# A change to a kernel

A Trainium2 kernel in raw Bass. Each change is traced through the code before it is run; then its result is given, and at the end why.

## The inputs

From the reference program:

~~~python
kernel_name = 'mk_adaln_d1_jaxref_r8_d071d9'
_drawn_inputs = setup_inputs
def setup_inputs(seed: int=0):
    np.random.seed(seed)
    _w = jnp.asarray
    def _L0_attn_setup():
        import jax, jax.numpy as jnp
        import numpy as np
        BLOCK_H = 32
        BLOCK_W = 32
        N_FEAT = 512
        K_FEAT = 512
        key = jax.random.key(seed)
        k1, k2, k3 = jax.random.split(key, 3)
        data = jax.random.normal(k1, (4, 128, K_FEAT), dtype=jnp.float32)
        weight = jax.random.normal(k2, (N_FEAT, K_FEAT), dtype=jnp.float32) * 0.02
        nb, kb = (N_FEAT // BLOCK_H, K_FEAT // BLOCK_W)
        block_pattern = jax.random.randint(k3, (nb, kb), 0, 2, dtype=jnp.int32)
        mask = jnp.repeat(jnp.repeat(block_pattern, BLOCK_H, axis=0), BLOCK_W, axis=1)
        return {'data': data, 'weight': weight, 'mask': mask}
    _L0_attn_in = _L0_attn_setup()
    def _L0_ffn_setup():
        import jax, jax.numpy as jnp
        import numpy as np
        HIDDEN = 512
        INTER = 1376
        SPARSITY = 0.5
        def _ternary_weight(key, out_dim, in_dim, sparsity):
            k_mask, k_sign = jax.random.split(key)
            nonzero = jax.random.bernoulli(k_mask, 1.0 - sparsity, (out_dim, in_dim))
            sign = jnp.where(jax.random.bernoulli(k_sign, 0.5, (out_dim, in_dim)), 1.0, -1.0)
            return (nonzero * sign).astype(jnp.float32)
        key = jax.random.key(seed)
        kx, kg, ku, kd, ksg, ksu, ksd = jax.random.split(key, 7)
        x = jax.random.normal(kx, (4, 256, HIDDEN), dtype=jnp.float32)
        Wg = _ternary_weight(kg, INTER, HIDDEN, SPARSITY)
        Wu = _ternary_weight(ku, INTER, HIDDEN, SPARSITY)
        Wd = _ternary_weight(kd, HIDDEN, INTER, SPARSITY)
        ag = jax.random.uniform(ksg, (INTER,), dtype=jnp.float32, minval=0.5, maxval=1.5) / np.sqrt(HIDDEN)
        au = jax.random.uniform(ksu, (INTER,), dtype=jnp.float32, minval=0.5, maxval=1.5) / np.sqrt(HIDDEN)
        ad = jax.random.uniform(ksd, (HIDDEN,), dtype=jnp.float32, minval=0.5, maxval=1.5) / np.sqrt(INTER)
        return {'x': x, 'Wg': Wg, 'Wu': Wu, 'Wd': Wd, 'ag': ag, 'au': au, 'ad': ad}
    _L0_ffn_in = _L0_ffn_setup()
    _L0_c = _w((lambda *s: np.random.randn(*s).astype(np.float32) * 0.05)(2, 512))
    _L0_wmod = _w((lambda *s: np.random.randn(*s).astype(np.float32) * 0.05)(512, 6 * 512) * 512 ** (-0.5))
    _d = {'L0_attn_data': _L0_attn_in['data'], 'L0_attn_weight': _L0_attn_in['weight'], 'L0_attn_mask': _L0_attn_in['mask'], 'L0_ffn_Wg': _L0_ffn_in['Wg'], 'L0_ffn_Wu': _L0_ffn_in['Wu'], 'L0_ffn_Wd': _L0_ffn_in['Wd'], 'L0_ffn_ag': _L0_ffn_in['ag'], 'L0_ffn_au': _L0_ffn_in['au'], 'L0_ffn_ad': _L0_ffn_in['ad'], 'L0_c': _L0_c, 'L0_wmod': _L0_wmod}
    _x0 = _d['L0_attn_data']
    _d['L0_attn_data'] = jax.random.normal(jax.random.fold_in(jax.random.key(seed), 1), (2, 512, 512), dtype=_x0.dtype)
    del _x0
    return _d
def setup_inputs(seed=0):
    import zlib
    import numpy as np
    out = dict(_drawn_inputs(seed))
    spreads = {}
    factors = {'L0_ffn_ag': 3.044, 'L0_ffn_au': 3.55, 'L0_ffn_ad': 3.581}
    for name, (base, spread) in spreads.items():
        noise = np.random.default_rng([zlib.crc32(name.encode()), seed]).standard_normal(out[name].shape)
        drawn = base * np.exp(spread * noise) if base else spread * noise
        out[name] = jnp.asarray(drawn.astype(out[name].dtype))
    for name, factor in factors.items():
        out[name] = (out[name] * factor).astype(out[name].dtype)
    return out
~~~

## The kernel

This version passes the check below. Parts that the changes do not touch are left out, as marked.

~~~python
from contextlib import ExitStack
import concourse.bass as bass
from concourse import mybir
F32 = mybir.dt.float32
F32R = mybir.dt.float32r
I32 = mybir.dt.int32
U16 = mybir.dt.uint16
U8 = mybir.dt.uint8
ALU = mybir.AluOpType
ACT = mybir.ActivationFunctionType
AX_X = mybir.AxisListType.X
P = 128
D = 512
KT = D // P
NB = 2
TT = 4
SEQ = TT * P
F = 1376
C = -(-F // P)
FT = F - (C - 1) * P
BLK = 32
NBLK = D // BLK
EPS = 1e-5
GATE_MIN = 0.25
STEPS = NB * C
LAG = 2
CHECKS_AT = {0: 1, 1: 2, 2: 2, 3: 2, 4: 1}
GROUPS = [(0, 3), (3, 6), (6, C)]
GROUP_OF = [g for g, (a, b) in enumerate(GROUPS) for _ in range(a, b)]
def gu_bank(s, u):
    return (2 * s + u + 2) % 3
def adaln_block(nc, x, att_w, att_mask, cond, mod_ln1, mod_ln2, mod_gate, w_gu, w_gu_tail, w_down,
                scales, scales_tail, down_scale, out):
    with ExitStack() as ctx:
        def sb(name, shape, dt=F32):
            return ctx.enter_context(nc.sbuf_tensor(name, shape, dt))
        def sem(name):
            return ctx.enter_context(nc.semaphore(name))
        xt = sb("xt", [P, NB * TT, D])
        xn = sb("xn", [P, TT, D])
        ht = sb("ht", [P, NB, KT, 2, SEQ], F32R)
        hbuf = sb("hbuf", [P, 2, SEQ])
        awork = sb("awork", [P, KT, D])
        maskt = sb("maskt", [P, KT, D], I32)
        wsplit = sb("wsplit", [P, KT * 2, D], F32R)
        modw = sb("modw", [P, 3, KT, D])
        rows = sb("rows", [P, 3, D])
        wffn = sb("wffn", [P, C, 3 * D])
# ... lines 49 to 57 left out
        ident = sb("ident", [P, P])
# ... lines 59 to 76 left out
        def raw_gu(c, u, k):
            return wffn[:, c, (u * KT + k) * P:(u * KT + k + 1) * P]
        def raw_d(c):
            return wffn[:, c, 2 * D:3 * D]
        def whi_d(s):
            return wsplit[:, 6 + s % 3, :] if s % 3 < 2 else whi_d2[:, :]
        bank = [ctx.enter_context(nc.psum_tensor(f"bank{i}", [P, D], F32)) for i in range(8)]
# ... lines 84 to 88 left out
        d_ln2 = [sem(f"d_ln2_{k}") for k in range(2)]
# ... lines 90 to 95 left out
        ident_z = sem("ident_z")
        ident_ok = sem("ident_ok")
        consts_ok = sem("consts_ok")
        sel_ok = sem("sel_ok")
        silu_c = sem("silu_c")
        rows_done = sem("rows_done")
        rows_copied = sem("rows_copied")
        cols_done = sem("cols_done")
        modc_ok = sem("modc_ok")
        gate_s = sem("gate_s")
        gate_a = sem("gate_a")
# ... lines 107 to 114 left out
        w_hi = sem("w_hi")
        w_lo = sem("w_lo")
        bn_done = sem("bn_done")
        stats_ok = sem("stats_ok")
        veps_ok = sem("veps_ok")
        rstd_ok = sem("rstd_ok")
        xn_ok = sem("xn_ok")
        xt_done = sem("xt_done")
        h_ok = sem("h_ok")
        h_hi = sem("h_hi")
        h_lo = sem("h_lo")
        att_done = sem("att_done")
        att_read = sem("att_read")
        x1_ok = sem("x1_ok")
        checked = sem("checked")
        flagv_ok = sem("flagv_ok")
        flag_done = sem("flag_done")
        flag_ok = sem("flag_ok")
        wgu_hi = sem("wgu_hi")
        wd_hi = sem("wd_hi")
        gate_mm = sem("gate_mm")
        up_mm = sem("up_mm")
        silu_ok = sem("silu_ok")
        inner_ok = sem("inner_ok")
        in_hi = sem("in_hi")
        in_lo = sem("in_lo")
        down_mm = sem("down_mm")
        acc_mm = sem("acc_mm")
        acc_read = sem("acc_read")
        out_ok = sem("out_ok")
        def wait_down(eng, s):
            if s % C == C - 1:
                eng.wait_ge(acc_mm, TT * (s // C + 1))
            else:
                eng.wait_ge(down_mm, s - s // C + 1)
        block = ctx.enter_context(nc.Block())
        @block.sync
        def _(sp):
            sp.dma_start(condt[:, :, :], cond).then_inc(d_cond, 16)
            for t in range(TT):
                sp.dma_start(xt[:, t, :], x[t * P:(t + 1) * P, :]).then_inc(d_x[t], 16)
            def load_att(k):
                sp.dma_start(maskt[:, k, :], att_mask[k * P:(k + 1) * P, :]).then_inc(d_mask[k], 16)
                sp.dma_start(modw[:, k // 2, 2 * (k % 2):2 * (k % 2) + 2, :], mod_ln1[k])\
                  .then_inc(d_ln1[k], 16)
                sp.dma_start(awork[:, k, :], att_w[k * P:(k + 1) * P, :]).then_inc(d_att[k], 16)
            def load_x(t):
                sp.dma_start(xt[:, t, :], x[t * P:(t + 1) * P, :]).then_inc(d_x[t], 16)
            for k in range(KT - 1):
                load_att(k)
            load_x(TT)
            load_x(TT + 1)
            load_att(KT - 1)
            load_x(TT + 2)
            load_x(TT + 3)
            sp.dma_start(modw[:, 2, :, :], mod_gate[0]).then_inc(d_gate[0], 16)
            for h in range(2):
                sp.wait_ge(rows_done, 2 * h + 2)
                sp.dma_start(modw[:, h, :, :], mod_ln2[h]).then_inc(d_ln2[h], 16)
            for c in range(C):
                if c < C - 1:
                    sp.dma_start(wffn[:, c, 0:2 * D], w_gu[c]).then_inc(d_ffn[c], 16)
                    sp.dma_start(raw_d(c), w_down[c * P:(c + 1) * P, :]).then_inc(d_ffn[c], 16)
                else:
                    sp.wait_ge(tail_zero, 1)
                    sp.dma_start(wffn[:, c, 0:2 * D].rearrange("p (n i) -> p n i", i=P)[:, :, 0:FT],
                                 w_gu_tail).then_inc(d_ffn[c], 16)
                    sp.dma_start(wffn[0:FT, c, 2 * D:3 * D], w_down[c * P:F, :])\
                      .then_inc(d_ffn[c], 16)
                if c == 4:
                    sp.wait_ge(rows_done, KT + 1)
                    sp.dma_start(modw[:, 2, :, :], mod_gate[1]).then_inc(d_gate[1], 16)
            for n in range(NB * TT):
                sp.wait_ge(out_ok, n + 1)
                sp.dma_start(out[n * P:(n + 1) * P, :], xt[:, n, :]).then_inc(d_out, 16)
            sp.wait_ge(d_out, 16 * NB * TT)
        @block.gpsimd
        def _(pool):
            pool.memset(ident[:, :], 0.0).then_inc(ident_z, 1)
            pool.memset(mhalf[:, :], -0.5).then_inc(ident_z, 1)
            pool.wait_ge(ident_z, 2)
            pool.affine_select(out=ident[:, :], in_=ident[:, :], compare_op=ALU.not_equal, fill=1.0,
                               base=0, pattern=[[-1, P]], channel_multiplier=1).then_inc(ident_ok, 1)
            def inverse_deviation(q):
                pool.wait_ge(stats_ok, TT * (q + 1))
                pool.tensor_scalar(veps[:, q, :], mv[:, q, :, 1], EPS, None, ALU.add)\
                    .then_inc(veps_ok, 1)
                pool.wait_ge(veps_ok, q + 1)
                pool.tensor_tensor(rstd[:, q, :], veps[:, q, :], mhalf[:, :], ALU.pow)\
                    .then_inc(rstd_ok, 1)
            def mask_weights(k):
                pool.wait_ge(d_att[k], 16)
                pool.wait_ge(keep_ok, k + 1)
                w = awork[:, k, :].rearrange("p (b i) -> p b i", i=BLK)
                pool.tensor_tensor(w, w, keep[:, k, :].unsqueeze(2).to_broadcast([P, NBLK, BLK]),
                                   ALU.mult).then_inc(masked, 1)
                pool.wait_ge(masked, k + 1)
                pool.wait_ge(w_hi, k + 1)
                pool.tensor_tensor(wsplit[:, 2 * k + 1, :], awork[:, k, :],
                                   wsplit[:, 2 * k, :].bitcast(F32), ALU.subtract).then_inc(w_lo, 1)
            def add_to_x(b, t):
                n = b * TT + t
                pool.wait_ge(att_read, n + 1)
                pool.tensor_tensor(xt[:, n, :], xt[:, n, :], xn[:, t, :], ALU.add).then_inc(x1_ok, 1)
            inverse_deviation(0)
            for k in range(KT):
                mask_weights(k)
            inverse_deviation(1)
            for b in range(NB):
                for t in range(TT):
                    add_to_x(b, t)
                inverse_deviation(2 + b)
            for t in range(TT):
                pool.wait_ge(acc_read, t + 1)
                pool.tensor_tensor(xt[:, t, :], xt[:, t, :], xn[:, t, :], ALU.add)\
                    .then_inc(out_ok, 1)
        @block.scalar
        def _(act):
            act.dma_start(scal[:, 0:C - 1, :], scales).then_inc(d_small, 16)
            act.dma_start(adc[:, :], down_scale).then_inc(d_small, 16)
            act.wait_ge(zeroed, 2)
# ... lines 236 to 239 left out
            ROWS_BANK = [6, 6, 6, 6, 6, 2, 2, 3]
            ROWS_SLOT = [0, 1, 0, 1, 2, 0, 1, 2]
            ROWS_LAST = {2: 0, 3: 1, 5: 2, 6: 3, 7: 4}
            def copy_rows(n):
                w = D // 2 if n < KT else D
                act.wait_ge(rows_done, n + 1)
                if n in ROWS_LAST:
                    act.wait_ge(cols_done, ROWS_LAST[n] + 1)
                act.activation(rows[:, ROWS_SLOT[n], 0:w], bank[ROWS_BANK[n]][:, 0:w], ACT.Copy)\
                   .then_inc(rows_copied, 1)
            def copy_gate(n, src):
                act.wait_ge(gate_done, n + 1)
                act.wait_ge(msum_ok, KT)
                act.activation(gates[:, n, :], src[:, :], ACT.Copy).then_inc(gate_ok, 1)
            def modulate(n):
                q, k = divmod(n, KT)
                layer, b = divmod(q, NB)
                act.wait_ge(xt_done, n + 1)
                act.wait_ge(modc_ok, k + 1 if layer == 0 else KT + 1 + k // 2)
                if n >= 2:
                    act.wait_ge(h_lo, n - 1)
                src = bank[4 + n % 2] if q < 2 else bank[n % 2] if q == 2 else bank[3]
                act.activation(hbuf[:, n % 2, :], src[:, :], ACT.Identity,
                               bias=modc[:, layer, k, 2 + b:3 + b],
                               scale=modc[:, layer, k, b:b + 1]).then_inc(h_ok, 1)
            def round_att(k):
                act.wait_ge(masked, k + 1)
                act.activation(wsplit[:, 2 * k, :], awork[:, k, :], ACT.Copy).then_inc(w_hi, 1)
            def check_chunk(c):
                act.wait_ge(d_ffn[c], 32)
                if c == C - 1:
                    act.wait_ge(tail_zero, 1)
                if c:
                    act.wait_ge(checked, c)
                low = wffn[:, c, :].bitcast(U16).rearrange("p (n h) -> p n h", h=2)[:, :, 0]
                act.activation(junk[:, :], low, ACT.Copy, accum_out=chk[:, c:c + 1])\
                   .then_inc(checked, 1)
            def round_gu(s):
                act.wait_ge(d_ffn[s % C], 32)
                if s >= 2:
                    act.wait_ge(up_mm, s - 1)
                act.activation(whi_gu[:, s % 2, :], wffn[:, s % C, 0:2 * D], ACT.Copy)\
                   .then_inc(wgu_hi, 1)
            def round_d(s):
                if s >= 3:
                    wait_down(act, s - 3)
                act.activation(whi_d(s), raw_d(s % C), ACT.Copy).then_inc(wd_hi, 1)
            for k in range(KT):
                copy_rows(k)
                round_att(k)
                modulate(k)
            modulate(4)
            copy_rows(4)
            modulate(5)
            copy_gate(0, bank[6])
            copy_gate(1, bank[7])
            modulate(6)
            modulate(7)
            check_at = iter(range(C))
            copy_rows(5)
            copy_rows(6)
            for _ in range(GROUPS[0][1]):
                check_chunk(next(check_at))
            round_gu(0)
            for n in range(8, 12):
                modulate(n)
            for s in range(STEPS):
                if s + 1 < STEPS:
                    round_gu(s + 1)
                act.wait_ge(gate_mm, s + 1)
                if s == 0:
                    act.wait_ge(d_small, 48)
# ... lines 312 to 315 left out
                round_d(s)
                for _ in range(CHECKS_AT.get(s, 0)):
                    c = next(check_at, None)
                    if c is not None:
                        check_chunk(c)
                if s == 3:
                    copy_rows(7)
# ... lines 323 to 326 left out
                if 6 <= s < 10:
                    modulate(6 + s)
        @block.vector
        def _(dve):
# ... lines 331 to 341 left out
            dve.memset(wffn[:, C - 1, :], 0.0).then_inc(tail_zero, 1)
            dve.wait_ge(ident_ok, 1)
            dve.tensor_reduce(sel[:, :], ident[:, :].rearrange("p (j r) -> p r j", r=BLK)[:, 0:NB, :],
                              AX_X, ALU.add).then_inc(sel_ok, 1)
            def stats(q, t):
                n = q * TT + t
                if q < 2:
                    dve.wait_ge(d_x[n], 16)
                else:
                    dve.wait_ge(x1_ok, n - NB * TT + 1)
                dve.bn_stats(bns[:, q, t, :], xt[:, n % (NB * TT), :]).then_inc(bn_done, 1)
                dve.wait_ge(bn_done, n + 1)
                dve.bn_aggr(mv[:, q, t, :], bns[:, q, t, :]).then_inc(stats_ok, 1)
            def normalise(q):
                dve.wait_ge(rstd_ok, q + 1)
                dve.wait_ge(stats_ok, TT * (q + 1))
                if q:
                    dve.wait_ge(xt_done, TT * q)
                if q >= 2:
                    dve.wait_ge(x1_ok, TT * (q - 1))
                for t in range(TT):
                    dve.tensor_scalar(xn[:, t, :], xt[:, q % NB * TT + t, :], mv[:, q, t, 0:1],
                                      rstd[:, q, t:t + 1], ALU.subtract, ALU.mult).then_inc(xn_ok, 1)
            def sum_mask(k):
                dve.wait_ge(d_mask[k], 16)
                dve.tensor_reduce(msum[:, k, :], maskt[:, k, :].rearrange("p (b i) -> p b i", i=BLK),
                                  AX_X, ALU.add).then_inc(msum_ok, 1)
            def keep_blocks(k):
                dve.wait_ge(blk_done, k + 1)
                dve.tensor_scalar(keep[:, k, :], bank[7][:, 0:NBLK], 0.0, None, ALU.is_gt)\
                   .then_inc(keep_ok, 1)
            def mod_columns(n):
                dve.wait_ge(cols_done, n + 1 if n < KT else n + 2)
                dve.wait_ge(consts_ok, 6)
                if n < KT:
                    dve.tensor_tensor(modc[:, 0, n, :], bank[7][:, 0:4], oneplus[:, 0:4], ALU.add)\
                       .then_inc(modc_ok, 1)
                else:
                    k = 2 * (n - KT)
                    dve.tensor_tensor(modc[:, 1, k:k + 2, :],
                                      bank[3][:, 0:8].rearrange("p (k v) -> p k v", v=4),
                                      oneplus[:, :].rearrange("p (k v) -> p k v", v=4), ALU.add)\
                       .then_inc(modc_ok, 1)
            def split(n):
                q, k = divmod(n, KT)
                b = q % NB
                dve.wait_ge(h_ok, n + 1)
                if q >= 2:
                    dve.wait_ge(att_done, TT * (b + 1))
                dve.tensor_copy(ht[:, b, k, 0, :], hbuf[:, n % 2, :]).then_inc(h_hi, 1)
                dve.wait_ge(h_hi, n + 1)
                dve.tensor_tensor(ht[:, b, k, 1, :], hbuf[:, n % 2, :],
                                  ht[:, b, k, 0, :].bitcast(F32), ALU.subtract).then_inc(h_lo, 1)
            def guard_gate(layer, src):
                dve.wait_ge(cols_done, (KT if layer == 0 else 2 * KT - 1) + 1)
                g = src[:, 0:KT * NB].rearrange("p (k b) -> p k b", b=NB)
                half_sign, gate = gscr[:, layer, :, :], gcol[:, layer, :, :]
                dve.tensor_scalar(half_sign, g, 0.0, 0.5, ALU.is_ge, ALU.subtract)\
                   .then_inc(gate_s, 1)
                dve.wait_ge(gate_s, layer + 1)
                dve.scalar_tensor_tensor(gate, half_sign, 2.0, g, ALU.mult, ALU.mult)\
                   .then_inc(gate_a, 1)
                dve.wait_ge(gate_a, layer + 1)
                dve.scalar_tensor_tensor(gate, gate, GATE_MIN, half_sign, ALU.max, ALU.mult)\
                   .then_inc(gate_m, 1)
                if layer == 1:
                    dve.wait_ge(gate_m, 2)
                    dve.wait_ge(d_small, 48)
                    dve.tensor_tensor(gate, gate, adc[:, :].unsqueeze(2).to_broadcast([P, KT, NB]),
                                      ALU.mult).then_inc(gcol_ok, 1)
            def gate_linear(b, t):
                n = b * TT + t
                dve.wait_ge(att_done, n + 1)
                dve.wait_ge(gate_ok, b + 1)
                dve.wait_ge(xt_done, TT * NB + TT * b)
                if b:
                    dve.wait_ge(x1_ok, TT)
                dve.scalar_tensor_tensor(xn[:, t, :], bank[4 * b + t][:, :], 2.0, gates[:, b, :],
                                         ALU.mult, ALU.mult).then_inc(att_read, 1)
            def flag_vector(g):
                a, z = GROUPS[g]
                dve.wait_ge(checked, z)
                dve.tensor_reduce(flagv[:, g:g + 1], chk[:, a:z], AX_X, ALU.max)\
                   .then_inc(flagv_ok, 1)
            def read_flag(g):
                dve.wait_ge(flag_done, g + 1)
                dve.tensor_scalar(flags[0:1, g:g + 1], bank[3][0:1, 0:1], 0.0, None, ALU.is_gt)\
                   .then_inc(flag_ok, 1)
            def ffn_inner(s):
# ... lines 431 to 445 left out
                dve.wait_ge(in_hi, s + 1)
                dve.tensor_tensor(lo, inner[:, s % 2, :], hi.bitcast(F32), ALU.subtract)\
                   .then_inc(in_lo, 1)
            def gate_ffn(b, t):
                n = b * TT + t
                dve.wait_ge(acc_mm, n + 1)
                dve.wait_ge(gate_ok, NB + b + 1)
                dve.wait_ge(xt_done, 4 * TT)
                if b:
                    dve.wait_ge(out_ok, TT)
                dve.scalar_tensor_tensor(xn[:, t, :], bank[4 + t][:, :], 2.0, gates[:, 2 + b, :],
                                         ALU.mult, ALU.mult).then_inc(acc_read, 1)
            for t in range(TT):
                stats(0, t)
            sum_mask(0)
            keep_blocks(0)
            normalise(0)
            mod_columns(0)
            sum_mask(1)
            keep_blocks(1)
            split(0)
            sum_mask(2)
            mod_columns(1)
            keep_blocks(2)
            split(1)
            stats(1, 0)
            sum_mask(3)
            mod_columns(2)
            keep_blocks(3)
            stats(1, 1)
            split(2)
            mod_columns(3)
            stats(1, 2)
            stats(1, 3)
            split(3)
            normalise(1)
            guard_gate(0, bank[7])
            split(4)
            split(5)
            gate_linear(0, 0)
            gate_linear(0, 1)
            gate_linear(0, 2)
            gate_linear(0, 3)
            split(6)
            stats(2, 0)
            stats(2, 1)
            split(7)
            stats(2, 2)
            stats(2, 3)
            mod_columns(4)
            mod_columns(5)
            normalise(2)
            flag_vector(0)
            read_flag(0)
            for n in range(8, 12):
                split(n)
            for s in range(STEPS):
                if s == 0:
                    for t in range(TT):
                        gate_linear(1, t)
                if s == 2:
                    read_flag(1)
# ... lines 508 to 510 left out
                if s == 0:
                    stats(3, 0)
                    stats(3, 1)
                if s == 1:
                    stats(3, 2)
                    stats(3, 3)
                    flag_vector(1)
                if s == 2:
                    normalise(3)
                if s == 4:
                    flag_vector(2)
                    guard_gate(1, bank[3])
                if 6 <= s < 10:
                    split(6 + s)
                if s == C + LAG - 1:
                    for t in range(TT):
# ... lines 527 to 533 left out
        def _(pe):
            def mod_rows(n, w, src, dst):
                if n == 0:
                    pe.wait_ge(silu_c, 1)
                for j in range(KT):
                    last = pe.matmul(dst[32 * j:32 * (j + 1), 0:w], sc[:, j, :], src(j), start=True, stop=True)
                last.then_inc(rows_done, 1)
            def rows_ln1(k):
                pe.wait_ge(d_ln1[k], 16)
                if k:
                    pe.wait_ge(rows_copied, k)
                m = modw[:, k // 2, 2 * (k % 2):2 * (k % 2) + 2, :].rearrange("p a n -> p (a n)")
                mod_rows(k, D // 2, lambda j: m[:, j * (D // 2):(j + 1) * (D // 2)], bank[6])
            def columns(slot, count, dst):
                pe.wait_ge(sel_ok, 1)
                for i in range(count):
                    last = pe.matmul(dst[:, NB * i:NB * (i + 1)], rows[:, slot, i * P:(i + 1) * P],
                                     sel[:, :], start=True, stop=True)
                last.then_inc(cols_done, 1)
            def columns_ln1(k):
                pe.wait_ge(rows_copied, k + 1)
                pe.wait_ge(keep_ok, k + 1)
                columns(k % 2, 2, bank[7])
            def mask_blocks(k):
                pe.wait_ge(msum_ok, k + 1)
                pe.wait_ge(consts_ok, 6)
                if k:
                    pe.wait_ge(modc_ok, k)
                pe.matmul(bank[7][:, 0:NBLK], blkones[:, :], msum[:, k, :], start=True, stop=True)\
                  .then_inc(blk_done, 1)
            def transposes(n):
                q, k = divmod(n, KT)
                dst = bank[4 + n % 2] if q < 2 else bank[n % 2] if q == 2 else bank[3]
                if k == 0:
                    pe.wait_ge(xn_ok, TT * (q + 1))
                if q == 2 and k < 2:
                    pe.wait_ge(att_read, k + 1)
                elif q == 3:
                    pe.wait_ge(h_ok, n)
                elif n >= 2:
                    pe.wait_ge(h_ok, n - 1)
                for t in range(TT):
                    last = pe.transpose(dst[:, t * P:(t + 1) * P], xn[:, t, k * P:(k + 1) * P],
                                        ident[:, :])
                last.then_inc(xt_done, 1)
            def linear_part(b, k, t, part):
                for wpart in range(2):
                    if b == 0 and t == 0 and part == 0:
                        pe.wait_ge(w_lo if wpart else w_hi, k + 1)
                    last = pe.matmul(bank[4 * b + t][:, :],
                                     ht[:, b, k, part, t * P:(t + 1) * P],
                                     wsplit[:, 2 * k + wpart, :],
                                     start=(k == 0 and part == 0 and wpart == 0),
                                     stop=(k == KT - 1 and part == 1 and wpart == 1))
                return last
            def linear(b, k, t):
                if t == 0:
                    pe.wait_ge(h_lo, TT * b + k + 1)
                if b == 1 and k == 0:
                    if t < 2:
                        pe.wait_ge(h_ok, 7 + t)
                    else:
                        pe.wait_ge(gate_ok, t - 1)
                linear_part(b, k, t, 0)
                last = linear_part(b, k, t, 1)
                if k == KT - 1:
                    last.then_inc(att_done, 1)
            def gate_all(layer, b, dst):
                for k in range(KT):
                    last = pe.matmul(dst[:, k * P:(k + 1) * P],
                                     gcol[:, layer, k, b:b + 1].to_broadcast([P, P]), ident[:, :],
                                     start=True, stop=True)
                last.then_inc(gate_done, 1)
            def flag_sum(g):
                pe.wait_ge(flagv_ok, g + 1)
                pe.matmul(bank[3][0:1, 0:1], flagv[:, g:g + 1], onecol[:, :], start=True, stop=True)\
                  .then_inc(flag_done, 1)
            general = []
            def load_flag(g):
                pe.wait_ge(flag_ok, g + 1)
                general.append(pe.value_load(flags[0:1, g:g + 1], min_val=0, max_val=1))
            def gate_up_product(s, u, k, part, native):
                b, c = divmod(s, C)
                w = whi_gu[:, s % 2, (u * KT + k) * P:(u * KT + k + 1) * P]
                h = ht[:, b, k, part, :]
                if native:
                    w, h = raw_gu(c, u, k), h.bitcast(F32)
                return pe.matmul(bank[gu_bank(s, u)][:, :], w, h, start=(k == 0 and part == 0),
                                 stop=(k == KT - 1 and part == 1))
            def gate_up_first():
                pe.wait_ge(wgu_hi, 1)
                pe.wait_ge(rows_copied, 7)
                pe.wait_ge(h_ok, 11)
                def products(native):
                    for k in range(KT):
                        for part in range(2):
                            pe.wait_ge(h_lo if part else h_hi, TT * NB + k + 1)
                            for u in range(2):
                                last = gate_up_product(0, u, k, part, native)
                                if k == KT - 1 and part == 1:
                                    last.then_inc(up_mm if u else gate_mm, 1)
                with pe.If(general[0]):
                    products(True)
                with pe.Else():
                    products(False)
            def gate_up(s):
                b, c = divmod(s, C)
                pe.wait_ge(wgu_hi, s + 1)
                def products(u, native, done):
                    for k in range(KT):
                        if c == 0 and u == 0:
                            pe.wait_ge(h_lo, TT * (2 + b) + k + 1)
                        for part in range(2):
                            last = gate_up_product(s, u, k, part, native)
                    last.then_inc(done, 1)
                if s == 1:
                    pe.wait_ge(h_ok, 12)
                else:
                    pe.wait_ge(inner_ok, s - 1)
                yes = general[GROUP_OF[c]]
                with pe.If(yes):
                    products(0, True, gate_mm)
                with pe.Else():
                    products(0, False, gate_mm)
                pe.wait_ge(silu_ok, s)
                with pe.If(yes):
                    products(1, True, up_mm)
                with pe.Else():
                    products(1, False, up_mm)
            def down(s):
# ... lines 664 to 666 left out
                def products(t, native):
                    for part in range(2):
                        h = wsplit[:, 2 * (s % 3) + part, t * P:(t + 1) * P]
                        w = whi_d(s)
                        if native:
                            h, w = h.bitcast(F32), raw_d(c)
                        last = pe.matmul(bank[4 + t][:, :], h, w, start=(c == 0 and part == 0),
                                         stop=(c == C - 1 and part == 1))
                    if c == C - 1:
                        last.then_inc(acc_mm, 1)
                    elif t == TT - 1:
                        last.then_inc(down_mm, 1)
                if c == 0:
                    if b == 0:
                        pe.wait_ge(att_read, 2 * TT)
                    else:
                        pe.wait_ge(acc_read, TT)
                with pe.If(general[GROUP_OF[c]]):
                    for t in range(TT):
                        products(t, True)
                with pe.Else():
                    for t in range(TT):
                        products(t, False)
            def gate_rows():
                pe.wait_ge(d_gate[0], 16)
                pe.wait_ge(rows_copied, KT)
                mod_rows(4, D, lambda j: modw[:, 2, j, :], bank[6])
            def gate_columns():
                pe.wait_ge(rows_copied, KT + 1)
                pe.wait_ge(modc_ok, KT)
                columns(2, KT, bank[7])
            def gate_first(b):
                pe.wait_ge(gate_m, 1)
                gate_all(0, b, bank[6 + b])
            mask_blocks(0)
            rows_ln1(0)
            columns_ln1(0)
            pe.wait_ge(ident_ok, 1)
            transposes(0)
            transposes(1)
            mask_blocks(1)
            rows_ln1(1)
            columns_ln1(1)
            between = {
                (0, 0): [lambda: mask_blocks(2)],
                (0, 1): [lambda: rows_ln1(2)],
                (0, 2): [lambda: transposes(2)],
                (0, 3): [lambda: columns_ln1(2)],
                (1, 0): [lambda: mask_blocks(3)],
                (1, 1): [lambda: rows_ln1(3)],
                (1, 2): [lambda: transposes(3)],
                (1, 3): [lambda: columns_ln1(3)],
                (3, 0): [gate_rows, lambda: transposes(4)],
                (3, 1): [lambda: transposes(5), gate_columns],
                (3, 2): [lambda: gate_first(0)],
                (3, 3): [lambda: gate_first(1), lambda: transposes(6), lambda: transposes(7)],
            }
            for k in range(KT):
                if k == 0:
                    pe.wait_ge(h_hi, 1)
                    for t in range(TT):
                        linear_part(0, 0, t, 0)
                for t in range(TT):
                    if k:
                        linear(0, k, t)
                    else:
                        pe.wait_ge(h_lo, 1)
                        linear_part(0, 0, t, 1)
                    for more in between.get((k, t), []):
                        more()
            for k in range(KT):
                for t in range(TT):
                    linear(1, k, t)
                    if (k, t) == (0, 3):
                        pe.wait_ge(d_ln2[0], 16)
                        pe.wait_ge(att_read, 3)
                        mod_rows(5, D, lambda j: modw[:, 0, j, :], bank[2])
                    if (k, t) == (1, 1):
                        pe.wait_ge(rows_copied, 6)
                        pe.wait_ge(att_read, 4)
                        columns(0, KT, bank[3])
                        pe.wait_ge(d_ln2[1], 16)
                        mod_rows(6, D, lambda j: modw[:, 1, j, :], bank[2])
                    if (k, t) == (2, 0):
                        pe.wait_ge(rows_copied, 7)
                        pe.wait_ge(modc_ok, KT + 1)
                        columns(1, KT, bank[3])
                    if (k, t) == (3, 0):
                        transposes(8)
                        transposes(9)
                    if (k, t) == (3, 2):
                        transposes(10)
            transposes(11)
            pe.wait_ge(modc_ok, KT + 2)
            flag_sum(0)
            load_flag(0)
            for s in range(STEPS + LAG):
                if s == GROUPS[1][0]:
                    load_flag(1)
                if s == GROUPS[2][0]:
                    load_flag(2)
                if s == 0:
                    gate_up_first()
                elif s < STEPS:
                    gate_up(s)
                if s == 2:
                    flag_sum(1)
                if s == 5:
                    pe.wait_ge(gcol_ok, 1)
                    flag_sum(2)
                if s >= LAG:
                    down(s - LAG)
                if s == 3:
                    pe.wait_ge(d_gate[1], 16)
                    mod_rows(7, D, lambda j: modw[:, 2, j, :], bank[3])
                if s == 4:
                    pe.wait_ge(rows_copied, 8)
                    columns(2, KT, bank[3])
                if 6 <= s < 10:
                    transposes(6 + s)
# ... lines 787 to 792 left out
def kernel(L0_attn_data, L0_attn_weight, L0_attn_mask, L0_ffn_Wg, L0_ffn_Wu, L0_ffn_Wd, L0_ffn_ag,
# ... lines 794 to 797 left out
    def c_(a):
        return np.ascontiguousarray(a)
# ... lines 800 to 803 left out
    def ln_weights(scale, shift):
        w = wmod[:, :, [scale, shift], :].reshape(KT, P, 2, KT, P)
        return w.transpose(3, 1, 0, 2, 4)
# ... lines 807 to 827 left out
    args = [nc.dram_tensor(f"in_{name}", a.shape, mybir.dt.from_np(a.dtype), kind="ExternalInput").ap()
            for name, a in arrays.items()]
    args.append(nc.dram_tensor("out_0", (NB * SEQ, D), F32, kind="ExternalOutput").ap())
# ... lines 831 to 834 left out
~~~

## The check

Each version is built for the chip and then run in the instruction-level simulator with its race detector on. The run must end, and the outputs must be finite and agree with the reference within bounds. A version can fail by a data race, a semaphore race, a deadlock, NaN or inf, wrong values, a read of memory that it has not written, or a refusal by the build. The simulator fills memory that was never written with NaN and refuses most reads of bytes that still belong to an earlier tile. The race detector takes semaphore waits and drains, with what follows from them, as order. Queue order serves between TensorE's matmuls and transposes, except in the row-tile case below; on another engine it does not order a compute instruction's write after an earlier compute instruction's read, whatever the distance. It also counts as data races, when nothing orders them, two engines on one PSUM bank and 32-partition quadrant, reads included; two matmuls from different row tiles of one tiling mode into one bank and quadrant; and two Pool instructions in which different Q7 cores both read or both write the same 16 partitions, the cores being counted from each operand's start partition. A wait on an engine's compute instruction covers its earlier compute instructions. Most reads of SBUF or PSUM bytes last written under another tensor's name are refused, padding included.

## Change 1, to the kernel above

~~~diff
--- before.py
+++ after.py
@@ -23,8 +23,9 @@
 EPS = 1e-5
 GATE_MIN = 0.25
 STEPS = NB * C
+WARM_UP = 22
 LAG = 2
-CHECKS_AT = {0: 1, 1: 2, 2: 2, 3: 2, 4: 1}
+CHECKS_AT = {0: 1, 1: 1, 2: 2, 3: 2, 4: 1}
 GROUPS = [(0, 3), (3, 6), (6, C)]
 GROUP_OF = [g for g, (a, b) in enumerate(GROUPS) for _ in range(a, b)]
 def gu_bank(s, u):
@@ -121,8 +122,8 @@
         xn_ok = sem("xn_ok")
         xt_done = sem("xt_done")
         h_ok = sem("h_ok")
-        h_hi = sem("h_hi")
-        h_lo = sem("h_lo")
+        h_hi = [sem(f"h_hi{q}") for q in range(2 * NB)]
+        h_lo = [sem(f"h_lo{q}") for q in range(2 * NB)]
         att_done = sem("att_done")
         att_read = sem("att_read")
         x1_ok = sem("x1_ok")
@@ -142,6 +143,8 @@
         acc_mm = sem("acc_mm")
         acc_read = sem("acc_read")
         out_ok = sem("out_ok")
+        def wait_split(eng, n):
+            eng.wait_ge(h_lo[n // KT], n % KT + 1)
         def wait_down(eng, s):
             if s % C == C - 1:
                 eng.wait_ge(acc_mm, TT * (s // C + 1))
@@ -168,10 +171,12 @@
             load_x(TT + 2)
             load_x(TT + 3)
             sp.dma_start(modw[:, 2, :, :], mod_gate[0]).then_inc(d_gate[0], 16)
-            for h in range(2):
-                sp.wait_ge(rows_done, 2 * h + 2)
-                sp.dma_start(modw[:, h, :, :], mod_ln2[h]).then_inc(d_ln2[h], 16)
+            sp.wait_ge(rows_done, 2)
+            sp.dma_start(modw[:, 0, :, :], mod_ln2[0]).then_inc(d_ln2[0], 16)
             for c in range(C):
+                if c == 1:
+                    sp.wait_ge(rows_done, 4)
+                    sp.dma_start(modw[:, 1, :, :], mod_ln2[1]).then_inc(d_ln2[1], 16)
                 if c < C - 1:
                     sp.dma_start(wffn[:, c, 0:2 * D], w_gu[c]).then_inc(d_ffn[c], 16)
                     sp.dma_start(raw_d(c), w_down[c * P:(c + 1) * P, :]).then_inc(d_ffn[c], 16)
@@ -216,14 +221,25 @@
                 n = b * TT + t
                 pool.wait_ge(att_read, n + 1)
                 pool.tensor_tensor(xt[:, n, :], xt[:, n, :], xn[:, t, :], ALU.add).then_inc(x1_ok, 1)
+            def low_part(k):
+                pool.wait_ge(h_hi[1], k + 1)
+                pool.tensor_tensor(ht[:, 1, k, 1, :], hbuf[:, k % 2, :],
+                                   ht[:, 1, k, 0, :].bitcast(F32), ALU.subtract)\
+                    .then_inc(h_lo[1], 1)
             inverse_deviation(0)
             for k in range(KT):
                 mask_weights(k)
             inverse_deviation(1)
-            for b in range(NB):
-                for t in range(TT):
-                    add_to_x(b, t)
-                inverse_deviation(2 + b)
+            for k in range(3):
+                low_part(k)
+            add_to_x(0, 0)
+            low_part(3)
+            for t in range(1, TT):
+                add_to_x(0, t)
+            inverse_deviation(2)
+            for t in range(TT):
+                add_to_x(1, t)
+            inverse_deviation(3)
             for t in range(TT):
                 pool.wait_ge(acc_read, t + 1)
                 pool.tensor_tensor(xt[:, t, :], xt[:, t, :], xn[:, t, :], ALU.add)\
@@ -257,7 +273,7 @@
                 act.wait_ge(xt_done, n + 1)
                 act.wait_ge(modc_ok, k + 1 if layer == 0 else KT + 1 + k // 2)
                 if n >= 2:
-                    act.wait_ge(h_lo, n - 1)
+                    wait_split(act, n - 2)
                 src = bank[4 + n % 2] if q < 2 else bank[n % 2] if q == 2 else bank[3]
                 act.activation(hbuf[:, n % 2, :], src[:, :], ACT.Identity,
                                bias=modc[:, layer, k, 2 + b:3 + b],
@@ -288,18 +304,20 @@
                 copy_rows(k)
                 round_att(k)
                 modulate(k)
+            check_at = iter(range(C))
             modulate(4)
             copy_rows(4)
             modulate(5)
             copy_gate(0, bank[6])
+            modulate(6)
             copy_gate(1, bank[7])
-            modulate(6)
             modulate(7)
-            check_at = iter(range(C))
+            check_chunk(next(check_at))
             copy_rows(5)
+            check_chunk(next(check_at))
             copy_rows(6)
-            for _ in range(GROUPS[0][1]):
-                check_chunk(next(check_at))
+            check_chunk(next(check_at))
+            check_chunk(next(check_at))
             round_gu(0)
             for n in range(8, 12):
                 modulate(n)
@@ -379,7 +397,7 @@
                 else:
                     k = 2 * (n - KT)
                     dve.tensor_tensor(modc[:, 1, k:k + 2, :],
-                                      bank[3][:, 0:8].rearrange("p (k v) -> p k v", v=4),
+                                      bank[7 - n][:, 0:8].rearrange("p (k v) -> p k v", v=4),
                                       oneplus[:, :].rearrange("p (k v) -> p k v", v=4), ALU.add)\
                        .then_inc(modc_ok, 1)
             def split(n):
@@ -388,10 +406,12 @@
                 dve.wait_ge(h_ok, n + 1)
                 if q >= 2:
                     dve.wait_ge(att_done, TT * (b + 1))
-                dve.tensor_copy(ht[:, b, k, 0, :], hbuf[:, n % 2, :]).then_inc(h_hi, 1)
-                dve.wait_ge(h_hi, n + 1)
-                dve.tensor_tensor(ht[:, b, k, 1, :], hbuf[:, n % 2, :],
-                                  ht[:, b, k, 0, :].bitcast(F32), ALU.subtract).then_inc(h_lo, 1)
+                dve.tensor_copy(ht[:, b, k, 0, :], hbuf[:, n % 2, :]).then_inc(h_hi[q], 1)
+                if q != 1:
+                    dve.wait_ge(h_hi[q], k + 1)
+                    dve.tensor_tensor(ht[:, b, k, 1, :], hbuf[:, n % 2, :],
+                                      ht[:, b, k, 0, :].bitcast(F32), ALU.subtract)\
+                       .then_inc(h_lo[q], 1)
             def guard_gate(layer, src):
                 dve.wait_ge(cols_done, (KT if layer == 0 else 2 * KT - 1) + 1)
                 g = src[:, 0:KT * NB].rearrange("p (k b) -> p k b", b=NB)
@@ -463,15 +483,15 @@
             mod_columns(0)
             sum_mask(1)
             keep_blocks(1)
+            sum_mask(2)
             split(0)
-            sum_mask(2)
+            keep_blocks(2)
             mod_columns(1)
-            keep_blocks(2)
             split(1)
             stats(1, 0)
             sum_mask(3)
+            keep_blocks(3)
             mod_columns(2)
-            keep_blocks(3)
             stats(1, 1)
             split(2)
             mod_columns(3)
@@ -479,23 +499,21 @@
             stats(1, 3)
             split(3)
             normalise(1)
+            split(4)
             guard_gate(0, bank[7])
-            split(4)
             split(5)
+            split(6)
             gate_linear(0, 0)
             gate_linear(0, 1)
+            split(7)
             gate_linear(0, 2)
             gate_linear(0, 3)
-            split(6)
-            stats(2, 0)
-            stats(2, 1)
-            split(7)
-            stats(2, 2)
-            stats(2, 3)
+            for t in range(TT):
+                stats(2, t)
             mod_columns(4)
+            flag_vector(0)
+            normalise(2)
             mod_columns(5)
-            normalise(2)
-            flag_vector(0)
             read_flag(0)
             for n in range(8, 12):
                 split(n)
@@ -588,7 +606,7 @@
                 return last
             def linear(b, k, t):
                 if t == 0:
-                    pe.wait_ge(h_lo, TT * b + k + 1)
+                    wait_split(pe, TT * b + k)
                 if b == 1 and k == 0:
                     if t < 2:
                         pe.wait_ge(h_ok, 7 + t)
@@ -622,12 +640,12 @@
                                  stop=(k == KT - 1 and part == 1))
             def gate_up_first():
                 pe.wait_ge(wgu_hi, 1)
-                pe.wait_ge(rows_copied, 7)
+                pe.wait_ge(modc_ok, KT + 2)
                 pe.wait_ge(h_ok, 11)
                 def products(native):
                     for k in range(KT):
                         for part in range(2):
-                            pe.wait_ge(h_lo if part else h_hi, TT * NB + k + 1)
+                            pe.wait_ge((h_lo if part else h_hi)[2], k + 1)
                             for u in range(2):
                                 last = gate_up_product(0, u, k, part, native)
                                 if k == KT - 1 and part == 1:
@@ -642,7 +660,7 @@
                 def products(u, native, done):
                     for k in range(KT):
                         if c == 0 and u == 0:
-                            pe.wait_ge(h_lo, TT * (2 + b) + k + 1)
+                            wait_split(pe, TT * (2 + b) + k)
                         for part in range(2):
                             last = gate_up_product(s, u, k, part, native)
                     last.then_inc(done, 1)
@@ -698,17 +716,19 @@
             def gate_first(b):
                 pe.wait_ge(gate_m, 1)
                 gate_all(0, b, bank[6 + b])
+            pe.wait_ge(ident_ok, 1)
+            for _ in range(WARM_UP):
+                pe.matmul(bank[0][:, 0:P], ident[:, :], ident[:, :], start=True, stop=True)
             mask_blocks(0)
             rows_ln1(0)
             columns_ln1(0)
-            pe.wait_ge(ident_ok, 1)
             transposes(0)
             transposes(1)
             mask_blocks(1)
             rows_ln1(1)
             columns_ln1(1)
+            mask_blocks(2)
             between = {
-                (0, 0): [lambda: mask_blocks(2)],
                 (0, 1): [lambda: rows_ln1(2)],
                 (0, 2): [lambda: transposes(2)],
                 (0, 3): [lambda: columns_ln1(2)],
@@ -723,14 +743,14 @@
             }
             for k in range(KT):
                 if k == 0:
-                    pe.wait_ge(h_hi, 1)
+                    pe.wait_ge(h_hi[0], 1)
                     for t in range(TT):
                         linear_part(0, 0, t, 0)
                 for t in range(TT):
                     if k:
                         linear(0, k, t)
                     else:
-                        pe.wait_ge(h_lo, 1)
+                        wait_split(pe, 0)
                         linear_part(0, 0, t, 1)
                     for more in between.get((k, t), []):
                         more()
@@ -747,18 +767,19 @@
                         columns(0, KT, bank[3])
                         pe.wait_ge(d_ln2[1], 16)
                         mod_rows(6, D, lambda j: modw[:, 1, j, :], bank[2])
-                    if (k, t) == (2, 0):
+                    if (k, t) == (1, 3):
                         pe.wait_ge(rows_copied, 7)
+                        columns(1, KT, bank[2])
+                    if (k, t) == (2, 2):
                         pe.wait_ge(modc_ok, KT + 1)
-                        columns(1, KT, bank[3])
-                    if (k, t) == (3, 0):
+                        flag_sum(0)
+                    if (k, t) == (2, 3):
                         transposes(8)
                         transposes(9)
+                    if (k, t) == (3, 1):
+                        transposes(10)
                     if (k, t) == (3, 2):
-                        transposes(10)
-            transposes(11)
-            pe.wait_ge(modc_ok, KT + 2)
-            flag_sum(0)
+                        transposes(11)
             load_flag(0)
             for s in range(STEPS + LAG):
                 if s == GROUPS[1][0]:
~~~

### Trace

**1. The diff, hunk by hunk.**
- Constants: `WARM_UP = 22` is new; `CHECKS_AT[1]` goes from 2 to 1.
- `h_hi`, `h_lo`: each becomes a list of four semaphores indexed by q; `wait_split(eng, n)` is new.
- SP: the `mod_ln2[1]` load into `modw[:, 1]` moves behind the chunk 0 loads.
- Pool: `low_part(k)` is new (hbuf, `ht[:, 1, k, 1]`, `h_lo[1]`) and is interleaved with `add_to_x`.
- ACT: `modulate` uses `wait_split`; `modulate(6)` goes before `copy_gate(1)`; four chunk checks come early, between the row copies.
- DVE: `mod_columns(4)` and `(5)` read `bank[7 - n]`; `split` leaves out the low part for q = 1; the orders of `sum_mask`, `keep_blocks`, `mod_columns`, `guard_gate`, `split`, `flag_vector` and `normalise` change.
- PE: waits move to the new lists; `gate_up_first` waits on `modc_ok`; warm-up matmuls write bank 0; `mask_blocks(2)` moves ahead of the linear loop; `columns(1)` goes to bank 2; `flag_sum(0)` and transposes 8 to 11 move earlier.

**2. Check counts.** Four checks run up front, then 1, 1, 2, 2, 1, which is 11 = C. `flag_vector(1)` at s = 1 needs `checked` 6: 4 + 1 + 1 = 6. `flag_vector(2)` at s = 4 needs 11, and the total reaches 11 there. Counts agree.

**3. Split semaphores.** Does `wait_split(act, n - 2)` protect hbuf? For n = 6 it is `h_lo[1] >= 1`, from Pool's `low_part(0)`, which waited for `h_hi[1] >= 1`, so both the DVE copy and the Pool subtract have read slot 0. For n = 9 it is `h_lo[1] >= 4`; for n = 10, `h_lo[2] >= 1`, from DVE. Each list entry has one incrementing engine. Pool has no PSUM operand in `low_part`, and its F32R destination matches `mask_weights`' form. All its operands start at partition 0, so each Q7 core stays on its own partitions. This holds.

**4. Warm-up.** The 22 matmuls read `ident` after `pe.wait_ge(ident_ok, 1)`. They write bank 0, which nobody reads before `linear_part(0, 0, 0, 0)` with `start=True`; the Trainium skill's PSUM page says that a first matmul clears the bits and overwrites. No leftover reaches a sum.

**5. SP order.** `modw[:, 1]` still waits for `rows_done` 4, and PE consumes it under `d_ln2[1]`. Chunk 0 goes out before that wait, and PE's first four row products need no FFN chunk. Nothing circular appears.

**6. The early DVE order against PE.** The question is whether moving `keep_blocks(2)` ahead of `mod_columns(1)` meets a wait in the other direction. The DVE list is now: `sum_mask(0)`, `keep_blocks(0)`, `normalise(0)`, `mod_columns(0)`, `sum_mask(1)`, `keep_blocks(1)`, `sum_mask(2)`, `split(0)`, `keep_blocks(2)`, `mod_columns(1)`.

On PE: warm-up, `mask_blocks(0)`, `rows_ln1(0)`, `columns_ln1(0)`, `transposes(0)`, `transposes(1)`, `mask_blocks(1)`, `rows_ln1(1)`, `columns_ln1(1)`, `mask_blocks(2)`.

Trips by hand:
- k = 0: `mask_blocks(0)` has no `modc_ok` wait; `blk_done` = 1; `keep_blocks(0)` runs. `columns_ln1(0)` makes `cols_done` 1, and `mod_columns(0)` makes `modc_ok` 1.
- k = 1: `mask_blocks(1)` waits `modc_ok >= 1`, met. `blk_done` = 2; `keep_blocks(1)` makes `keep_ok` 2. `columns_ln1(1)` needs `rows_copied` 2 and `keep_ok` 2. ACT's `copy_rows(1)` follows `round_att(0)` and `modulate(0)`, whose inputs are available. `cols_done` becomes 2.
- k = 2: `mask_blocks(2)` executes `if k: pe.wait_ge(modc_ok, k)`, so it needs `modc_ok >= 2`. The second increment is `mod_columns(1)`, the next entry on DVE after `keep_blocks(2)`.
- `keep_blocks(2)` executes `dve.wait_ge(blk_done, k + 1)`, so it needs `blk_done >= 3`, and the third increment is the matmul inside `mask_blocks(2)`.

PE stands at `modc_ok >= 2` with the value at 1; DVE stands at `blk_done >= 3` with the value at 2. Each waits for an instruction queued behind the other's wait.

**7. Can anything break the cycle?** `mask_blocks` and `keep_blocks` are unchanged by the diff. Among the printed lines `modc_ok` is incremented only in `mod_columns` and `blk_done` only in `mask_blocks`. Both engines issue in program order, and a wait blocks what follows it on that engine. The old order, `mod_columns(1)` then `keep_blocks(2)`, let the increment out first; that property is gone. The same inversion repeats with `keep_blocks(3)` before `mod_columns(2)`, as `mask_blocks(3)` needs `modc_ok >= 3`. No data value or timing enters, so the cycle is closed on every schedule.

**8. The later moves, briefly.** `mod_columns(4)` reads bank 3 at `cols_done` 6 and `mod_columns(5)` bank 2 at 7, matching `columns(0, KT, bank[3])` and `columns(1, KT, bank[2])`. `flag_sum(0)` waits `modc_ok` 5 before reusing bank 3. `gate_up_first` waits `modc_ok` 6 before bank 2 and `h_ok` 11 before bank 0. `transposes(11)` needs `h_ok` 10, from `modulate(9)`, which needs `low_part(3)` and so `split(7)`, ahead of it on DVE. `low_part(3)` follows `add_to_x(0, 0)`, whose `att_read` 1 comes from `gate_linear(0, 0)` earlier on DVE. These would be ordered if reached.

**9. Weighing.** The rest of the diff closes; step 6 does not. PE and DVE stop for ever early in the first attention phase, before any output is stored. No data race or unwritten read shows in the printed lines before that point. The expected result is a deadlock.

Verdict before the run: it deadlocks (chance of passing: 2 in 100).

### Result

The version deadlocked.

~~~text
DeadlockException: Deadlock detected!
simulate(): machine quiescent with 12 timeline(s) still parked — deadlock:
  Core 0: PE waits for DVE, DVE waits for PE.
  The program has branches, so an instruction said to be still to come may never run.
  Core 0: PE is stuck at I-1089 (Matmult, kernel.py:580): modc_ok (Sem148) is 1 and must be >= 2. DVE I-574 (TensorTensor, kernel.py:395) would add 1, but comes 2 instructions after I-571, where DVE is stuck; 4 more instructions would add to it.
  Core 0: DVE is stuck at I-571 (TensorScalarPtr, kernel.py:389): blk_done (Sem156) is 2 and must be >= 3. PE I-1089 (Matmult, kernel.py:580) would add 1, but PE is stuck at it; 1 more instruction would add to it.
  Core 0: ACT is stuck at I-222 (Activation, kernel.py:278): modc_ok (Sem148) is 1 and must be >= 2. DVE I-574 (TensorTensor, kernel.py:395) would add 1, but comes 2 instructions after I-571, where DVE is stuck; 4 more instructions would add to it.
  Core 0: PL is stuck at I-146 (TensorTensor, kernel.py:214): keep_ok (Sem157) is 2 and must be >= 3. DVE I-571 (TensorScalarPtr, kernel.py:389) would add 1, but DVE is stuck at it; 1 more instruction would add to it.
  Core 0: SP is stuck at I-79 (DMACopy, kerne
~~~

## Trying a fix

Steps 6 and 7 found it: PE I-1089 needs `modc_ok` 2 and has 1; DVE I-571 needs `blk_done` 3 and has 2. Bank 7 is shared, so `mask_blocks` must keep its wait. Both `mod_columns` calls must precede their `keep_blocks`. The message is cut at SP.

~~~diff
--- before.py
+++ after.py
@@ -486,11 +486,11 @@
             sum_mask(2)
             split(0)
+            mod_columns(1)
             keep_blocks(2)
-            mod_columns(1)
             split(1)
             stats(1, 0)
             sum_mask(3)
+            mod_columns(2)
             keep_blocks(3)
-            mod_columns(2)
             stats(1, 1)
             split(2)
~~~

`mod_columns(1)` now raises `modc_ok` to 2 before DVE waits for `blk_done` 3, and `mod_columns(2)` raises it to 3 before the wait for 4. Bank 7 keeps its column read ahead of each mask matmul. No count changes; `sum_mask(2)` and `mask_blocks(2)` stay early. The risk is a second fault in the later moves, which the deadlock hid; their printed waits close. Chance of passing: 88 in 100.

The patched version passed the check.

The pass confirms that the two swaps remove the cycle. The patched version was not run on a chip. The patch cures the fault and adds no wait. It gives up the early place of `keep_blocks(2)` and `keep_blocks(3)`, a small part of the change, and keeps `sum_mask(2)` and `mask_blocks(2)` early. The run tested both swaps together, so neither is proven alone; the code shows the same inversion at both.

## Why change 1 failed

The rule that decides the case comes from the code and the message: an engine halted at a wait does not reach its later increments.

Both waits also stand in the passing kernel. There `mod_columns(1)` came before `keep_blocks(2)` on DVE, and `mod_columns(2)` before `keep_blocks(3)`, so each increment was out before DVE halted.

A chip would hang too, since the waits are real semaphores; the Trainium skill's page on debugging hangs names unsatisfiable semaphore waits as a usual cause.

The trace in hindsight. Step 6 decided it, and step 7 rightly found no other increment in the printed lines and named the second inversion at `keep_blocks(3)`. The failing run stopped before reaching that one, but the patched version reverses it as well.

The patched version keeps the changes traced in steps 2 to 5 and 8: the check counts, the split semaphores, the warm-up, the DMA order and the bank 2 and bank 3 moves. It also keeps `mask_blocks(2)` ahead of the linear loop. Its pass settles those doubts for the check, but not for a chip.

To carry over. When calls are reordered on one engine, check each wait moved ahead of an increment: find the instruction on the other engine that satisfies the wait, and see whether that instruction, or anything ahead of it on its engine, waits for the increment now queued behind, directly or through a chain of waits on further engines.
